# A change to a kernel

A Trainium2 kernel in raw Bass. Each change is traced through the code before it is run; then its result is given, and at the end why.

## The inputs

From the reference program:

~~~python
kernel_name = 'mk_adaln_d2_jaxref_r8_5e7a4c'
~~~

The reference program's inputs, by name, type and shape:

~~~text
L0_attn_x: float32 [8, 512, 128]
L0_attn_Wq: float32 [128, 1024]
L0_attn_Wk: float32 [128, 256]
L0_attn_Wv: float32 [128, 256]
L0_attn_Wo: float32 [1024, 128]
L0_ffn_w_gate: float32 [352, 128]
L0_ffn_w_up: float32 [352, 128]
L0_ffn_w_down: float32 [128, 352]
L0_c: float32 [8, 128]
L0_wmod: float32 [128, 768]
L1_attn_Wq: float32 [128, 128]
L1_attn_bq: float32 [128]
L1_attn_Wk: float32 [128, 128]
L1_attn_bk: float32 [128]
L1_attn_Wv: float32 [128, 128]
L1_attn_bv: float32 [128]
L1_attn_Wo: float32 [128, 128]
L1_attn_bo: float32 [128]
L1_attn_rel_bias_table: float32 [32, 16]
L1_attn_grep_W: float32 [8, 8]
L1_attn_grep_b: float32 [8]
L1_attn_grep_a: float32 [1, 16, 1, 1]
L1_ffn_w_gate: float32 [352, 128]
L1_ffn_w_up: float32 [352, 128]
L1_ffn_w_down: float32 [128, 352]
L1_c: float32 [8, 128]
L1_wmod: float32 [128, 768]
~~~

## The kernel

This version passes the check below. Parts that the changes do not touch are left out, as marked.

~~~python
from contextlib import ExitStack
import numpy as np
import concourse.bass as bass
from concourse import mybir
F32 = mybir.dt.float32
BF16 = mybir.dt.bfloat16
FP16 = mybir.dt.float16
I32 = mybir.dt.int32
ALU = mybir.AluOpType
ACT = mybir.ActivationFunctionType
X = mybir.AxisListType.X
B, L, D = 8, 512, 128
QT = L // 128
TILES = B * QT
H0, KV0, DH0 = 16, 4, 64
G0 = H0 // KV0
PAIRS = H0 // 2
LN_EPS = 1e-5
SHIFT = 1024.0
WSCALE = 1024.0
NR = 4
BLK, INNER = 16, 352
FW = 6 * D + INNER
def modulation(nc, ctx, sb, c, wmod, out_t, out_bc, ident, tag):
    with ExitStack() as ex:
        def tsb(name, shape, dt=F32):
            return ex.enter_context(nc.sbuf_tensor(f"{tag}_{name}", shape, dt))
        def psb(name, shape, dt=F32):
            return ex.enter_context(nc.psum_tensor(f"{tag}_{name}", shape, dt))
        def sem(name):
            return ex.enter_context(nc.semaphore(f"{tag}_{name}"))
        c_sb = tsb("c", [B, D])
        e_sb = tsb("e", [B, D])
        s_sb = tsb("s", [B, D])
        cT = tsb("cT", [D, B])
        cB = tsb("cB", [D, B, 128])
        w = tsb("w", [D, 6 * D])
        mag = tsb("mag", [128, B, D])
        sgn = tsb("sgn", [128, B, D])
        pT = psb("pT", [D, 512])
        pM = psb("pM", [128, 2, 512])
        loaded, exped, silu_ok, tr_ok, ct_ok = sem("loaded"), sem("exped"), sem("silu"), sem("tr"), sem("ct")
        mt_ok, bc_ok, bc_used, chain = sem("mt"), sem("bc"), sem("bcu"), sem("chain")
        block = ex.enter_context(nc.Block())
        @block.sync
        def _(sp):
            sp.dma_start(c_sb[:], c).then_inc(loaded, 16)
            sp.dma_start(w[:], wmod).then_inc(loaded, 16)
        @block.scalar
        def _(act):
            act.wait_ge(loaded, 32)
            nc.scalar.activation(e_sb[:], c_sb[:], ACT.Exp, scale=-1.0).then_inc(exped, 1)
            for b in range(B):
                act.wait_ge(bc_ok, b + 1)
                nc.scalar.activation(out_bc[:, b, :, :], pM[:, b % 2, :].rearrange("p (a d) -> p a d", d=D),
                                     ACT.Copy).then_inc(bc_used, 1)
        @block.tensor
        def _(pe):
            pe.wait_ge(silu_ok, 1)
            nc.tensor.transpose(pT[:, 0:B], s_sb[:], ident[0:B, 0:B]).then_inc(tr_ok, 1)
            pe.wait_ge(ct_ok, 2)
            for j in range(2):
                last = nc.tensor.matmul(pT[:, 64 + j * B:64 + (j + 1) * B], w[:, j * D:(j + 1) * D], cT[:],
                                        start=True, stop=True)
            last.then_inc(mt_ok, 1)
            for b in range(B):
                if b >= 2:
                    pe.wait_ge(bc_used, b - 1)
                nc.tensor.matmul(pM[:, b % 2, :], cB[:, b, :], w[:, 2 * D:6 * D],
                                 start=True, stop=True).then_inc(bc_ok, 1)
        @block.vector
        def _(dve):
            n = [0]
            def link(ins):
                n[0] += 1
                ins.then_inc(chain, 1)
                dve.wait_ge(chain, n[0])
            dve.wait_ge(exped, 1)
            link(nc.vector.tensor_scalar(e_sb[:], e_sb[:], 1.0, None, ALU.add))
            link(nc.vector.reciprocal(e_sb[:], e_sb[:]))
            nc.vector.tensor_tensor(s_sb[:], c_sb[:], e_sb[:], ALU.mult).then_inc(silu_ok, 1)
            dve.wait_ge(tr_ok, 1)
            nc.vector.tensor_copy(cT[:], pT[:, 0:B]).then_inc(ct_ok, 1)
            nc.vector.tensor_copy(cB[:], pT[:, 0:B].unsqueeze(2).to_broadcast([D, B, 128])).then_inc(ct_ok, 1)
            dve.wait_ge(mt_ok, 1)
            nc.vector.tensor_copy(out_t[:, 0, :], pT[:, 64:64 + B])
            nc.vector.tensor_scalar(out_t[:, 1, :], pT[:, 64 + B:64 + 2 * B], 1.0, None, ALU.add)
            dve.wait_ge(bc_used, B)
            nc.vector.tensor_scalar(out_bc[:, :, 2, :], out_bc[:, :, 2, :], 1.0, None, ALU.add)
            for g in (0, 3):
                link(nc.vector.tensor_scalar(sgn[:], out_bc[:, :, g, :], 0.0, 2.0, ALU.is_ge, ALU.mult))
                link(nc.vector.tensor_scalar(mag[:].bitcast(I32), out_bc[:, :, g, :].bitcast(I32), 0x7FFFFFFF, None,
                                             ALU.bitwise_and))
                link(nc.vector.tensor_scalar(mag[:], mag[:], 0.25, None, ALU.max))
                link(nc.vector.scalar_tensor_tensor(out=out_bc[:, :, g, :], in0=sgn[:], scalar=-1.0,
                                                    in1=mag[:], op0=ALU.add, op1=ALU.mult))
FIRST, LAST = -7, 66
LOOP_FROM, PERIOD, ROUNDS = 3, 16, 3
# ... lines 99 to 101 left out
        def pair(p):
            return 0 <= p < B * PAIRS
# ... lines 104 to 164 left out
def layer0_attention(nc, x_sb, modT, mod_bc, ident, ffn_w, dram):
# ... lines 166 to 177 left out
    with ExitStack() as ex:
        def sb(name, shape, dt=F32):
            return ex.enter_context(nc.sbuf_tensor(f"a0_{name}", shape, dt))
        def psb(name, shape, dt=F32):
            return ex.enter_context(nc.psum_tensor(f"a0_{name}", shape, dt))
        def sem(name):
            return ex.enter_context(nc.semaphore(f"a0_{name}"))
# ... lines 185 to 197 left out
        wo = sb("wo", [128, PAIRS, D])
# ... lines 199 to 222 left out
        wq = probs[:, 0, 0, :, :].rearrange("p h l -> p (h l)")
        wk = probs[:, 0, 1, 0, 0:KV0 * DH0]
        wv = probs[:, 0, 1, 0, KV0 * DH0:2 * KV0 * DH0]
        wmod = probs[:, 0, 2, :, :].rearrange("p h l -> p (h l)")[:, 0:6 * D]
        chosen = probs[0:B, 0, 3, :, :].rearrange("p h (b m) -> p (h b) m", m=128)
        c_sb, e_sb, s_sb = (probs[0:B, 1, 0, 0, k * D:(k + 1) * D] for k in range(3))
        mod8 = probs[0:B, 1, 1, 0, :].rearrange("p (k d) -> p k d", k=4)
        sgn, mag = (probs[0:B, 1, 2, k, 0:2 * D].rearrange("p (k d) -> p k d", k=2) for k in range(2))
        cT = probs[:, 1, 3, 0, 0:B]
# ... lines 232 to 240 left out
        ready, exped, silu_ok, tr_ok, ct_ok, mt_ok, m8_full = (
            sem(n) for n in ("ready", "exped", "silu", "tr", "ct", "mt", "m8f"))
        modT_ok, mod8_ok, chosen_ok, chain, f_quant = (sem(n) for n in ("modt", "mod8", "chosen", "chain", "fq"))
# ... lines 244 to 256 left out
        block = ex.enter_context(nc.Block())
        LO_DVE, LO_POOL = (2, 6), (0, 1, 3, 4, 5, 7)
        N_DVE, N_POOL = len(LO_DVE), len(LO_POOL)
# ... lines 260 to 552 left out
            def link(ins):
                n_link[0] += 1
                ins.then_inc(chain, 1)
                dve.wait_ge(chain, n_link[0])
# ... lines 557 to 695 left out
        def _(pool):
# ... lines 697 to 703 left out
            def item(t, it):
# ... lines 705 to 723 left out
                elif kind == "HL":
                    b = it[1]
                    t.jobs(free, job[("HT", b)], 1)
                    nc.gpsimd.tensor_tensor(hT_lo[:, b % 2, :], hT[:], hT_hi[:, b % 2, :],
                                            ALU.subtract).then_inc(ht_done, 1)
                elif kind == "L" and it[2] in LO_POOL:
                    p, i = it[1:]
# ... lines 731 to 733 left out
                    nc.gpsimd.tensor_tensor(p_lo[:, p % 2, kt, h, :], pr, pr.bitcast(BF16)[:, 1:2 * L:2],
                                            ALU.subtract).then_inc(lo_pool, 1)
                elif kind == "W":
                    b = it[1]
                    t.jobs(free, job[it], 1)
                    nc.gpsimd.tensor_tensor(x_seq(t, b), x_seq(t, b), yg[:], ALU.add).then_inc(x_done, 1)
            run(pool, item)
KB, NB = D // BLK, INNER // BLK
K_TILES = [(0, 128), (128, 128), (256, 96)]
EXPONENT = 0x7F800000
MAGIC = 1.5 * 2.0 ** 22
TIE_DOWN = 1.0 - 2.0 ** -23
TINY = 1e-12
CURVE = (2.0 ** 23 / (4.24 ** 2 - 2.12 ** 2)) ** 0.5
LIFT = float(round((2.0 ** 23 - (CURVE * 2.12) ** 2) / 2 ** 15) * 2 ** 15)
def ffn(nc, x_sb, mod_bc, ident, w_gu, w_dn, tag):
    with ExitStack() as ex:
        def sb(name, shape, dt=F32):
            return ex.enter_context(nc.sbuf_tensor(f"{tag}_{name}", shape, dt))
        def psb(name, shape):
            return ex.enter_context(nc.psum_tensor(f"{tag}_{name}", shape, F32))
        def sem(name):
            return ex.enter_context(nc.semaphore(f"{tag}_{name}"))
# ... lines 757 to 767 left out
        c1 = sb("c1", [128, QT * KB, BLK], BF16)
# ... lines 769 to 778 left out
        ps_h = psb("ps_h", [D, QT * 128])
# ... lines 780 to 786 left out
        block = ex.enter_context(nc.Block())
        def has(g):
            return 0 <= g < B
        STEPS = range(-2, B + 1)
        @block.tensor
        def _(pe):
            def gate_up(g, half):
                pe.wait_ge(hT_read, g + 1)
                if 2 * g + half >= 1:
                    pe.wait_ge(gu_read, 2 * g + half)
                for t in range(2):
                    for a in range(2):
                        last = nc.tensor.matmul(ps_gu[:, t, a, 0:INNER],
                                                hqT[:, (2 * half + t) * 128:(2 * half + t + 1) * 128],
                                                w_gu[:, a * INNER:(a + 1) * INNER], start=True, stop=True)
                last.then_inc(gu_full, 1)
            def turn(g, half):
                pe.wait_ge(q2_ok, g + 1)
                if 2 * g + half >= 1:
                    pe.wait_ge(t_read, 2 * g + half)
                for t in range(2):
                    n0 = (2 * half + t) * INNER
                    for k, (k0, rows) in enumerate(K_TILES):
                        dst = ps_t[0:rows, k // 2, (k % 2) * 256 + t * 128:(k % 2) * 256 + (t + 1) * 128]
                        last = nc.tensor.transpose(dst, q2[:].rearrange("p n k -> p (n k)")[:, n0 + k0:n0 + k0 + rows],
                                                   ident[:])
                last.then_inc(t_full, 1)
            def down(g, half):
                pe.wait_ge(t_read, 2 * g + half + 1)
                if half == 0 and g >= 1:
                    pe.wait_ge(y_read, g)
                for t in range(2):
                    for k, (k0, rows) in enumerate(K_TILES):
                        last = nc.tensor.matmul(ps_y[:, 2 * half + t, :], h2T[0:rows, k, t * 128:(t + 1) * 128],
                                                w_dn[0:rows, k, :], start=(k == 0), stop=(k == 2))
                last.then_inc(y_full, 1)
            for i in STEPS:
                if has(i):
                    gate_up(i, 1)
                if has(i - 1):
                    turn(i - 1, 0)
                    down(i - 1, 0)
                    turn(i - 1, 1)
                    down(i - 1, 1)
                if has(i + 1):
                    pe.wait_ge(q1_ok, i + 2)
                    if i + 1 >= 1:
                        pe.wait_ge(hT_read, i + 1)
                    for t in range(QT):
                        last = nc.tensor.transpose(ps_h[:, t * 128:(t + 1) * 128],
                                                   q1[:].rearrange("p n k -> p (n k)")[:, t * D:(t + 1) * D], ident[:])
                    last.then_inc(hT_full, 1)
                    gate_up(i + 1, 0)
        @block.scalar
        def _(act):
            def sigmoid(g, half):
                act.wait_ge(gu_full, 2 * g + half + 1)
                nc.scalar.activation(sig[:], ps_gu[:, :, 0, 0:INNER], ACT.Sigmoid).then_inc(sig_ok, 1)
            for i in STEPS:
                if has(i):
                    sigmoid(i, 1)
                if has(i + 1):
                    act.wait_ge(r1_ok, i + 2)
                    nc.scalar.activation(c1[:], r1[:], ACT.Square, scale=CURVE).then_inc(c1_ok, 1)
                if has(i - 1):
                    for half in range(2):
                        n = 2 * (i - 1) + half
                        act.wait_ge(t_full, n + 1)
                        if n >= 1:
                            act.wait_ge(y_full, n)
                        nc.scalar.activation(h2T[:, 0:2, :], ps_t[:, 0, :].rearrange("p (k c) -> p k c", k=2), ACT.Copy)
                        nc.scalar.activation(h2T[0:96, 2, :], ps_t[0:96, 1, 0:256], ACT.Copy).then_inc(t_read, 1)
                if has(i + 1):
                    act.wait_ge(hT_full, i + 2)
                    nc.scalar.activation(hqT[:], ps_h[:], ACT.Copy).then_inc(hT_read, 1)
                if has(i):
                    act.wait_ge(r2_ok, i + 1)
                    nc.scalar.activation(c2[:], r2[:], ACT.Square, scale=CURVE).then_inc(c2_ok, 1)
                if has(i + 1):
                    sigmoid(i + 1, 0)
                if has(i + 2):
                    act.wait_ge(rstd_ok, i + 3)
                    x = x_sb[:, QT * (i + 2):QT * (i + 3), :]
                    for t in range(QT):
                        nc.scalar.activation(xhat[:, t, :], x[:, t, :], ACT.Identity, bias=shift[:, t:t + 1],
                                             scale=rstd[:, t:t + 1]).then_inc(xhat_ok, 1)
        @block.vector
        def _(dve):
# ... lines 875 to 890 left out
            def negated_round(r, c):
                flat = "p n k -> p (n k)"
                rf, cf = r[:].rearrange(flat), c[:].rearrange(flat)
                nc.vector.scalar_tensor_tensor(out=rf, in0=cf, scalar=LIFT, in1=rf, op0=ALU.add, op1=ALU.add)
                nc.vector.drain()
                return nc.vector.scalar_tensor_tensor(out=rf, in0=cf, scalar=LIFT, in1=rf, op0=ALU.add,
                                                      op1=ALU.subtract)
            for i in STEPS:
# ... lines 899 to 912 left out
                if has(i + 1):
                    dve.wait_ge(c1_ok, i + 2)
                    negated_round(r1, c1).then_inc(n1_ok, 1)
                if has(i):
                    nc.vector.drain()
# ... lines 918 to 939 left out
        @block.gpsimd
        def _(pool):
            nc.gpsimd.memset(consts[:, 0, :], -0.5)
            nc.gpsimd.memset(consts[:, 1, :], LN_EPS)
            nc.gpsimd.memset(consts[:, 2, :], 0.0)
            nc.gpsimd.drain()
            for i in STEPS:
                if has(i - 1):
                    g = i - 1
                    pool.wait_ge(n2_ok, g + 1)
                    if g >= 1:
                        pool.wait_ge(t_full, 2 * g)
                    nc.gpsimd.tensor_tensor(q2[:], r2[:], s2[:, 1, :].unsqueeze(2).to_broadcast([128, QT * NB, BLK]),
                                            ALU.mult).then_inc(q2_ok, 1)
                if has(i + 1):
                    g = i + 1
                    pool.wait_ge(n1_ok, g + 1)
                    if g >= 1:
                        pool.wait_ge(hT_full, g)
                    nc.gpsimd.tensor_tensor(q1[:], r1[:], s1[:, 1, :].unsqueeze(2).to_broadcast([128, QT * KB, BLK]),
                                            ALU.mult).then_inc(q1_ok, 1)
                if has(i + 2):
                    g = i + 2
                    pool.wait_ge(agg, g + 1)
                    nc.gpsimd.tensor_tensor(veps[:], mv[:, :, 1], consts[:, 1, :], ALU.add)
                    nc.gpsimd.tensor_tensor(negm[:], consts[:, 2, :], mv[:, :, 0], ALU.subtract)
                    nc.gpsimd.drain()
                    if g >= 1:
                        pool.wait_ge(xhat_ok, QT * g)
                    nc.gpsimd.tensor_tensor(rstd[:], veps[:], consts[:, 0, :], ALU.pow)
                    nc.gpsimd.drain()
                    nc.gpsimd.tensor_tensor(shift[:], negm[:], rstd[:], ALU.mult).then_inc(rstd_ok, 1)
H1, DH1 = 16, 8
NBUCK = 32
NG = 2 * H1
NW = 3 * D + NG
HB = B // 2
def layer1_weights(nc, ex, mod_bc, ident, dram, tag, w_all, b_hl, wo_g, bo_hl, bias, grep_a):
    with ExitStack() as e2:
        def tsb(name, shape, dt=F32):
            return e2.enter_context(nc.sbuf_tensor(f"{tag}_{name}", shape, dt))
        w = tsb("w", [D, 4, D])
        gw = tsb("gw", [D, 8])
        gws = tsb("gws", [D, 2])
        gm = tsb("gm", [D, NG])
        mask = tsb("mask", [D, H1])
        bq = tsb("bq", [D, 1])
        gb = tsb("gb", [1, 8])
        gbs = tsb("gbs", [1, 2])
        bo = tsb("bo", [1, D])
        b_all = tsb("b_all", [1, NW])
        b_lo = tsb("b_lo", [1, NW], FP16)
        bo_g = tsb("bo_g", [1, B * D])
        bo_lo = tsb("bo_lo", [1, B * D], FP16)
        table = tsb("table", [128, NBUCK, H1])
        pt = e2.enter_context(nc.psum_tensor(f"{tag}_pt", [D, 512], F32))
        pg = e2.enter_context(nc.psum_tensor(f"{tag}_pg", [D, 512], F32))
        loaded, masked, turned, biased, b_hi_ok, lo_ok, moved = (
            e2.enter_context(nc.semaphore(f"{tag}_{n}"))
            for n in ("loaded", "masked", "turned", "biased", "bhi", "lo", "moved"))
        block = e2.enter_context(nc.Block())
        LOADS = 14
        scale = DH1 ** -0.5
        @block.sync
        def _(sp):
            loads = [(w[:, k, :], dram[n]) for k, n in enumerate(("wq", "wk", "wv", "wo"))]
            loads += [(mask[:], dram["mask"]), (bq[:], dram["bq"].rearrange("(p o) -> p o", o=1)),
                      (gb[:], dram["gb"].rearrange("(o n) -> o n", o=1)),
                      (table[:].rearrange("p n h -> p (n h)"),
                       dram["table"].rearrange("(o n) h -> o (n h)", o=1).to_broadcast([128, NBUCK * H1])),
                      (grep_a[:], dram["ga"].rearrange("a h b c -> a (h b c)").to_broadcast([128, H1])),
                      (bo[:], dram["bo"].rearrange("(o n) -> o n", o=1))]
            loads += [(b_all[:, k * D:(k + 1) * D], dram[n].rearrange("(o n) -> o n", o=1))
                      for k, n in enumerate(("bq", "bk", "bv"))]
            loads += [(gw[:], dram["gw"])]
            assert len(loads) == LOADS
            for dst, src in loads:
                sp.dma_start(dst, src).then_inc(loaded, 16)
            sp.wait_ge(lo_ok, 1)
            sp.dma_start(b_hl[1:2, :], b_lo[:]).then_inc(moved, 16)
            sp.dma_start(bo_hl[1:2, :], bo_lo[:]).then_inc(moved, 16)
            sp.wait_ge(moved, 32)
        @block.gpsimd
        def _(pool):
            pool.wait_ge(loaded, LOADS * 16)
            flat = bias[:].rearrange("p t s h -> p (t s) h")
            for rel in range(1 - B, B):
                row = -rel if rel <= 0 else NBUCK // 2 + rel
                n = B - abs(rel)
                first = rel if rel >= 0 else -rel * B
                nc.gpsimd.tensor_copy(flat[:, first:first + (n - 1) * (B + 1) + 1:B + 1, :],
                                      table[:, row:row + 1, :].to_broadcast([128, n, H1]))
        @block.vector
        def _(dve):
            dve.wait_ge(loaded, LOADS * 16)
            nc.vector.tensor_reduce(gws[:], gw[:].rearrange("p (c j) -> p c j", c=2), axis=X, op=ALU.add)
            nc.vector.tensor_reduce(gbs[:], gb[:].rearrange("p (c j) -> p c j", c=2), axis=X, op=ALU.add)
            nc.vector.drain()
            for c in range(2):
                last = nc.vector.tensor_scalar(gm[:, c * H1:(c + 1) * H1], mask[:], gws[:, c:c + 1], None, ALU.mult)
            last.then_inc(masked, 1)
            nc.vector.tensor_tensor(bo_g[:].rearrange("o (b d) -> o b d", d=D), mod_bc[0:1, :, 0, :],
                                    bo[:].unsqueeze(1).to_broadcast([1, B, D]), ALU.mult)
            dve.wait_ge(turned, 1)
            nc.vector.tensor_tensor(b_all[:, 3 * D:NW].rearrange("o (c h) -> o c h", c=2),
                                    pg[0:1, 64:64 + NG].rearrange("o (c h) -> o c h", c=2),
                                    gbs[:].unsqueeze(2).to_broadcast([1, 2, H1]), ALU.add)
            nc.vector.tensor_scalar(b_all[:, 0:D], b_all[:, 0:D], scale, None, ALU.mult)
            nc.vector.drain()
            nc.vector.tensor_copy(b_hl[0:1, :], b_all[:])
            nc.vector.tensor_copy(bo_hl[0:1, :], bo_g[:])
            nc.vector.drain()
            nc.vector.tensor_tensor(b_lo[:], b_all[:], b_hl[0:1, :], ALU.subtract)
            nc.vector.tensor_tensor(bo_lo[:], bo_g[:], bo_hl[0:1, :], ALU.subtract).then_inc(lo_ok, 1)
            nc.vector.tensor_copy(w_all[:, 3 * D:NW], pg[:, 0:NG])
            nc.vector.tensor_tensor(wo_g[:], pg[:, 2 * D:3 * D].unsqueeze(1).to_broadcast([D, B, D]),
                                    mod_bc[:, :, 0, :], ALU.mult)
        @block.scalar
        def _(act):
            act.wait_ge(turned, 1)
            nc.scalar.activation(w_all[:, 0:D], pt[:, 0:D], ACT.Copy, scale=scale)
            nc.scalar.activation(w_all[:, D:3 * D], pt[:, D:3 * D], ACT.Copy)
        @block.tensor
        def _(pe):
            pe.wait_ge(masked, 1)
            for k in range(3):
                nc.tensor.transpose(pt[:, k * D:(k + 1) * D], w[:, k, :], ident[:])
            nc.tensor.transpose(pg[:, 2 * D:3 * D], w[:, 3, :], ident[:])
            nc.tensor.matmul(pg[:, 0:NG], w[:, 0, :], gm[:], start=True, stop=True)
            nc.tensor.matmul(pg[0:1, 64:64 + NG], bq[:], gm[:], start=True, stop=True).then_inc(turned, 1)
def layer1_attention(nc, x_sb, modT, mod_bc, ident, dram):
    tag = "a1"
    with ExitStack() as ex:
        def sb(name, shape, dt=F32):
            return ex.enter_context(nc.sbuf_tensor(f"{tag}_{name}", shape, dt))
        def psb(name, shape):
            return ex.enter_context(nc.psum_tensor(f"{tag}_{name}", shape, F32))
        def sem(name):
            return ex.enter_context(nc.semaphore(f"{tag}_{name}"))
        w_all = sb("w_all", [D, NW])
        b_hl = sb("b_hl", [2, NW], FP16)
        wo_g = sb("wo_g", [D, B, D])
        bo_hl = sb("bo_hl", [2, B * D], FP16)
        ones = sb("ones", [2, 128], FP16)
        bias = sb("bias", [128, B, B, H1])
        grep_a = sb("grep_a", [128, H1])
        layer1_weights(nc, ex, mod_bc, ident, dram, tag, w_all, b_hl, wo_g, bo_hl, bias, grep_a)
# ... lines 1087 to 1119 left out
        block = ex.enter_context(nc.Block())
        def has(r):
            return 0 <= r < QT
        job = {}
        def number(*key):
            job[key] = len(job)
# ... lines 1126 to 1140 left out
        def bank_of(*key):
            return ps_r[:, job[key] % 2, :]
# ... lines 1143 to 1409 left out
def program(nc, t, out):
    with ExitStack() as ex:
        def sb(name, shape, dt=F32):
            return ex.enter_context(nc.sbuf_tensor(name, shape, dt))
        x_sb = sb("x_sb", [128, TILES, D])
        ident = sb("ident", [128, 128])
        modT = sb("modT", [D, 2, B])
        mod_bc = sb("mod_bc", [128, B, 4, D])
        ffn_w = [(sb(f"w_gu{f}", [D, 2 * INNER]), sb(f"w_dn{f}", [128, 3, D])) for f in range(2)]
# ... lines 1419 to 1422 left out
        ffn(nc, x_sb, mod_bc, ident, *ffn_w[0], "f0")
        modulation(nc, ex, sb, t["c1"], t["wmod1"], modT, mod_bc, ident, "m1")
        layer1_attention(nc, x_sb, modT, mod_bc, ident, dict(
            wq=t["wq1"], wk=t["wk1"], wv=t["wv1"], wo=t["wo1"], bq=t["bq1"], bk=t["bk1"], bv=t["bv1"], bo=t["bo1"],
            table=t["table"], gw=t["gw"], gb=t["gb"], ga=t["ga"], mask=t["mask"]))
        ffn(nc, x_sb, mod_bc, ident, *ffn_w[1], "f1")
        with ExitStack() as e2:
            stored = e2.enter_context(nc.semaphore("stored"))
            block = e2.enter_context(nc.Block())
            @block.sync
            def _(sp):
                sp.dma_start(out.rearrange("b (t p) d -> p (b t) d", p=128), x_sb[:]).then_inc(stored, 16)
                sp.wait_ge(stored, 16)
NAMES = {
    "x": "L0_attn_x", "wq0": "L0_attn_Wq", "wk0": "L0_attn_Wk", "wv0": "L0_attn_Wv", "wo0": "L0_attn_Wo",
# ... lines 1438 to 1443 left out
def tables():
# ... lines 1445 to 1447 left out
    cos = np.tile(np.cos(emb).T, (2, 1)).astype(np.float32) / np.float32(WSCALE)
    sin = np.sin(emb).T.astype(np.float32) / np.float32(WSCALE)
    sin[:DH0 // 2] *= -1
    sin = np.tile(sin, (2, 1))
    return {"ident": np.eye(128, dtype=np.float32), "cos": cos, "sin": sin,
            "mask": np.repeat(np.eye(H1, dtype=np.float32), DH1, axis=0)}
def kernel(**inputs):
# ... lines 1455 to 1458 left out
    arrays["gw"] = np.ascontiguousarray(np.tile(arrays["gw"].T, (H1, 1)))
    arrays.update(tables())
    args = {k: nc.dram_tensor(f"in_{k}", a.shape, mybir.dt.from_np(a.dtype), kind="ExternalInput").ap()
            for k, a in arrays.items()}
    out = nc.dram_tensor("out_x", (B, L, D), F32, kind="ExternalOutput").ap()
# ... lines 1464 to 1467 left out
~~~

## The check

Each version is built for the chip and then run in the instruction-level simulator with its race detector on. The run must end, and the outputs must be finite and agree with the reference within bounds. A version can fail by a data race, a semaphore race, a deadlock, NaN or inf, wrong values, a read of memory that it has not written, or a refusal by the build. The simulator fills memory that was never written with NaN and refuses most reads of bytes that still belong to an earlier tile.

## Change 1, to the kernel above

~~~diff
--- before.py
+++ after.py
@@ -19,81 +19,13 @@
 SHIFT = 1024.0
 WSCALE = 1024.0
 NR = 4
+H1, DH1 = 16, 8
+NBUCK = 32
+NG = 2 * H1
+NW = 3 * D + NG
+HB = B // 2
 BLK, INNER = 16, 352
 FW = 6 * D + INNER
-def modulation(nc, ctx, sb, c, wmod, out_t, out_bc, ident, tag):
-    with ExitStack() as ex:
-        def tsb(name, shape, dt=F32):
-            return ex.enter_context(nc.sbuf_tensor(f"{tag}_{name}", shape, dt))
-        def psb(name, shape, dt=F32):
-            return ex.enter_context(nc.psum_tensor(f"{tag}_{name}", shape, dt))
-        def sem(name):
-            return ex.enter_context(nc.semaphore(f"{tag}_{name}"))
-        c_sb = tsb("c", [B, D])
-        e_sb = tsb("e", [B, D])
-        s_sb = tsb("s", [B, D])
-        cT = tsb("cT", [D, B])
-        cB = tsb("cB", [D, B, 128])
-        w = tsb("w", [D, 6 * D])
-        mag = tsb("mag", [128, B, D])
-        sgn = tsb("sgn", [128, B, D])
-        pT = psb("pT", [D, 512])
-        pM = psb("pM", [128, 2, 512])
-        loaded, exped, silu_ok, tr_ok, ct_ok = sem("loaded"), sem("exped"), sem("silu"), sem("tr"), sem("ct")
-        mt_ok, bc_ok, bc_used, chain = sem("mt"), sem("bc"), sem("bcu"), sem("chain")
-        block = ex.enter_context(nc.Block())
-        @block.sync
-        def _(sp):
-            sp.dma_start(c_sb[:], c).then_inc(loaded, 16)
-            sp.dma_start(w[:], wmod).then_inc(loaded, 16)
-        @block.scalar
-        def _(act):
-            act.wait_ge(loaded, 32)
-            nc.scalar.activation(e_sb[:], c_sb[:], ACT.Exp, scale=-1.0).then_inc(exped, 1)
-            for b in range(B):
-                act.wait_ge(bc_ok, b + 1)
-                nc.scalar.activation(out_bc[:, b, :, :], pM[:, b % 2, :].rearrange("p (a d) -> p a d", d=D),
-                                     ACT.Copy).then_inc(bc_used, 1)
-        @block.tensor
-        def _(pe):
-            pe.wait_ge(silu_ok, 1)
-            nc.tensor.transpose(pT[:, 0:B], s_sb[:], ident[0:B, 0:B]).then_inc(tr_ok, 1)
-            pe.wait_ge(ct_ok, 2)
-            for j in range(2):
-                last = nc.tensor.matmul(pT[:, 64 + j * B:64 + (j + 1) * B], w[:, j * D:(j + 1) * D], cT[:],
-                                        start=True, stop=True)
-            last.then_inc(mt_ok, 1)
-            for b in range(B):
-                if b >= 2:
-                    pe.wait_ge(bc_used, b - 1)
-                nc.tensor.matmul(pM[:, b % 2, :], cB[:, b, :], w[:, 2 * D:6 * D],
-                                 start=True, stop=True).then_inc(bc_ok, 1)
-        @block.vector
-        def _(dve):
-            n = [0]
-            def link(ins):
-                n[0] += 1
-                ins.then_inc(chain, 1)
-                dve.wait_ge(chain, n[0])
-            dve.wait_ge(exped, 1)
-            link(nc.vector.tensor_scalar(e_sb[:], e_sb[:], 1.0, None, ALU.add))
-            link(nc.vector.reciprocal(e_sb[:], e_sb[:]))
-            nc.vector.tensor_tensor(s_sb[:], c_sb[:], e_sb[:], ALU.mult).then_inc(silu_ok, 1)
-            dve.wait_ge(tr_ok, 1)
-            nc.vector.tensor_copy(cT[:], pT[:, 0:B]).then_inc(ct_ok, 1)
-            nc.vector.tensor_copy(cB[:], pT[:, 0:B].unsqueeze(2).to_broadcast([D, B, 128])).then_inc(ct_ok, 1)
-            dve.wait_ge(mt_ok, 1)
-            nc.vector.tensor_copy(out_t[:, 0, :], pT[:, 64:64 + B])
-            nc.vector.tensor_scalar(out_t[:, 1, :], pT[:, 64 + B:64 + 2 * B], 1.0, None, ALU.add)
-            dve.wait_ge(bc_used, B)
-            nc.vector.tensor_scalar(out_bc[:, :, 2, :], out_bc[:, :, 2, :], 1.0, None, ALU.add)
-            for g in (0, 3):
-                link(nc.vector.tensor_scalar(sgn[:], out_bc[:, :, g, :], 0.0, 2.0, ALU.is_ge, ALU.mult))
-                link(nc.vector.tensor_scalar(mag[:].bitcast(I32), out_bc[:, :, g, :].bitcast(I32), 0x7FFFFFFF, None,
-                                             ALU.bitwise_and))
-                link(nc.vector.tensor_scalar(mag[:], mag[:], 0.25, None, ALU.max))
-                link(nc.vector.scalar_tensor_tensor(out=out_bc[:, :, g, :], in0=sgn[:], scalar=-1.0,
-                                                    in1=mag[:], op0=ALU.add, op1=ALU.mult))
 FIRST, LAST = -7, 66
 LOOP_FROM, PERIOD, ROUNDS = 3, 16, 3
 def pipeline():
@@ -746,7 +678,7 @@
 TINY = 1e-12
 CURVE = (2.0 ** 23 / (4.24 ** 2 - 2.12 ** 2)) ** 0.5
 LIFT = float(round((2.0 ** 23 - (CURVE * 2.12) ** 2) / 2 ** 15) * 2 ** 15)
-def ffn(nc, x_sb, mod_bc, ident, w_gu, w_dn, tag):
+def ffn(nc, x_sb, mod_bc, ident, w_gu, w_dn, tag, nxt=None):
     with ExitStack() as ex:
         def sb(name, shape, dt=F32):
             return ex.enter_context(nc.sbuf_tensor(f"{tag}_{name}", shape, dt))
@@ -788,6 +720,57 @@
         def has(g):
             return 0 <= g < B
         STEPS = range(-2, B + 1)
+        if nxt is not None:
+            dram1, modT, mod_bc1, w_all, b_hl, wo_g, bo_hl, bias, grep_a = nxt
+            c_n, sg, s_n, bo8, bo_g = (sb(n, [B, D]) for n in ("c_n", "sg", "s_n", "bo8", "bo_g"))
+            bo_hi8, bo_lo8 = sb("bo_hi8", [B, D], FP16), sb("bo_lo8", [B, D], FP16)
+            cT, wmod, m8 = sb("cT", [D, B]), sb("wmod", [D, 6 * D]), sb("m8", [B, 4, D])
+            sgn, mag, chosen = sb("sgn", [B, 2, D]), sb("mag", [B, 2, D]), sb("chosen", [B, B, 128])
+            w4, wo_t = sb("w4", [D, 4, D]), sb("wo_t", [D, D])
+            gw, gws, gm, mask = sb("gw", [D, 8]), sb("gws", [D, 2]), sb("gm", [D, NG]), sb("mask", [D, H1])
+            bq, one = sb("bq", [D, 1]), sb("one", [D, 1])
+            gb, gbs, pg_row = sb("gb", [1, 8]), sb("gbs", [1, 2]), sb("pg_row", [1, NG])
+            b_all, b_lo = sb("b_all", [1, NW]), sb("b_lo", [1, NW], FP16)
+            table = sb("table", [128, NBUCK, H1])
+            (n_loaded, sg_ok, silu_ok, cT_ok, gws_ok, gm_ok, m8_raw, m8_ok, bc_ok, wo_t_ok, b_ok, b_hi_ok, b_lo_ok,
+             bo_g_ok, bo_hi_ok, bo_lo_ok, p_full, p_read, moved, one_ok) = (
+                sem(n) for n in ("nld sg silu cT gws gm m8r m8 bc wot b bhi blo bog bohi bolo pf pr moved one").split())
+            q_scale = DH1 ** -0.5
+            LOADS = 16
+            prepared = {(0, "A"): ("cT",), (1, "B"): ("modT",), (1, "C"): ("m8",), (1, "A"): ("qkv",),
+                        (2, "B"): ("gates",), (2, "A"): ("bc", 0)}
+            for b in range(1, B):
+                prepared[3 + (b - 1) // 3, "BCA"[(b - 1) % 3]] = ("bc", b)
+            number = {}
+            for i in STEPS:
+                for place in "BCA":
+                    if (i, place) in prepared:
+                        number[i, place] = len(number)
+        else:
+            prepared, number = {}, {}
+        if nxt is not None:
+            @block.sync
+            def _(sp):
+                loads = [(c_n[:], dram1["c"]), (wmod[:], dram1["wmod"])]
+                loads += [(w4[:, k, :], dram1[n]) for k, n in enumerate(("wq", "wk", "wv", "wo"))]
+                loads += [(mask[:], dram1["mask"]), (bq[:], dram1["bq"].rearrange("(p o) -> p o", o=1)),
+                          (gb[:], dram1["gb"].rearrange("(o n) -> o n", o=1)), (gw[:], dram1["gw"]),
+                          (table[:].rearrange("p n h -> p (n h)"),
+                           dram1["table"].rearrange("(o n) h -> o (n h)", o=1).to_broadcast([128, NBUCK * H1])),
+                          (grep_a[:], dram1["ga"].rearrange("a h b c -> a (h b c)").to_broadcast([128, H1])),
+                          (bo8[:], dram1["bo"].rearrange("(o n) -> o n", o=1).to_broadcast([B, D]))]
+                loads += [(b_all[:, k * D:(k + 1) * D], dram1[n].rearrange("(o n) -> o n", o=1))
+                          for k, n in enumerate(("bq", "bk", "bv"))]
+                assert len(loads) == LOADS
+                for dst, src in loads:
+                    sp.dma_start(dst, src).then_inc(n_loaded, 16)
+                sp.wait_ge(b_lo_ok, 1)
+                sp.dma_start(b_hl[1:2, :], b_lo[:]).then_inc(moved, 16)
+                sp.wait_ge(bo_hi_ok, 1)
+                sp.dma_start(bo_hl[0:1, :].rearrange("o (b d) -> o b d", d=D), bo_hi8[:]).then_inc(moved, 16)
+                sp.wait_ge(bo_lo_ok, 1)
+                sp.dma_start(bo_hl[1:2, :].rearrange("o (b d) -> o b d", d=D), bo_lo8[:]).then_inc(moved, 16)
+                sp.wait_ge(moved, 48)
         @block.tensor
         def _(pe):
             def gate_up(g, half):
@@ -820,15 +803,49 @@
                         last = nc.tensor.matmul(ps_y[:, 2 * half + t, :], h2T[0:rows, k, t * 128:(t + 1) * 128],
                                                 w_dn[0:rows, k, :], start=(k == 0), stop=(k == 2))
                 last.then_inc(y_full, 1)
+            def prepare(i, place):
+                what = prepared.get((i, place))
+                if what is None:
+                    return
+                n = number[i, place]
+                if n >= 1:
+                    pe.wait_ge(p_read, n)
+                if what[0] == "cT":
+                    pe.wait_ge(silu_ok, 1)
+                    last = nc.tensor.transpose(ps_h[:, 0:B], s_n[:], ident[0:B, 0:B])
+                elif what[0] == "modT":
+                    for j in range(2):
+                        last = nc.tensor.matmul(ps_h[:, j * B:(j + 1) * B], wmod[:, j * D:(j + 1) * D], cT[:],
+                                                start=True, stop=True)
+                elif what[0] == "m8":
+                    last = nc.tensor.matmul(ps_h[0:B, :], cT[:], wmod[:, 2 * D:6 * D], start=True, stop=True)
+                elif what[0] == "qkv":
+                    for k in range(3):
+                        last = nc.tensor.transpose(ps_h[:, k * D:(k + 1) * D], w4[:, k, :], ident[:])
+                elif what[0] == "gates":
+                    pe.wait_ge(gm_ok, 1)
+                    nc.tensor.transpose(ps_h[:, 2 * D:3 * D], w4[:, 3, :], ident[:])
+                    nc.tensor.matmul(ps_h[:, 0:NG], w4[:, 0, :], gm[:], start=True, stop=True)
+                    last = nc.tensor.matmul(ps_h[0:1, 64:64 + NG], bq[:], gm[:], start=True, stop=True)
+                else:
+                    pe.wait_ge(m8_ok, 1)
+                    last = nc.tensor.matmul(ps_h[:], chosen[:, what[1], :], m8[:].rearrange("p k d -> p (k d)"),
+                                            start=True, stop=True)
+                last.then_inc(p_full, 1)
             for i in STEPS:
                 if has(i):
                     gate_up(i, 1)
+                prepare(i, "B")
                 if has(i - 1):
                     turn(i - 1, 0)
                     down(i - 1, 0)
                     turn(i - 1, 1)
                     down(i - 1, 1)
+                prepare(i, "C")
                 if has(i + 1):
+                    ahead = sum(k[0] < i or (k[0] == i and k[1] in "BC") for k in number)
+                    if ahead:
+                        pe.wait_ge(p_read, ahead)
                     pe.wait_ge(q1_ok, i + 2)
                     if i + 1 >= 1:
                         pe.wait_ge(hT_read, i + 1)
@@ -837,14 +854,55 @@
                                                    q1[:].rearrange("p n k -> p (n k)")[:, t * D:(t + 1) * D], ident[:])
                     last.then_inc(hT_full, 1)
                     gate_up(i + 1, 0)
+                    prepare(i, "A")
         @block.scalar
         def _(act):
             def sigmoid(g, half):
                 act.wait_ge(gu_full, 2 * g + half + 1)
                 nc.scalar.activation(sig[:], ps_gu[:, :, 0, 0:INNER], ACT.Sigmoid).then_inc(sig_ok, 1)
+            def prepare(i, place):
+                what = prepared.get((i, place))
+                if what is None:
+                    return
+                act.wait_ge(p_full, number[i, place] + 1)
+                if what[0] == "cT":
+                    nc.scalar.activation(cT[:], ps_h[:, 0:B], ACT.Copy).then_inc(p_read, 1)
+                elif what[0] == "modT":
+                    nc.scalar.activation(modT[:, 0, :], ps_h[:, 0:B], ACT.Copy)
+                    act.wait_ge(one_ok, 1)
+                    nc.scalar.activation(modT[:, 1, :], ps_h[:, B:2 * B], ACT.Identity, bias=one[:], scale=1.0
+                                         ).then_inc(p_read, 1)
+                elif what[0] == "m8":
+                    nc.scalar.activation(m8[:].rearrange("p k d -> p (k d)"), ps_h[0:B, :], ACT.Copy
+                                         ).then_inc(m8_raw, 1)
+                    act.wait_ge(m8_raw, 1)
+                    nc.scalar.drain().then_inc(p_read, 1)
+                elif what[0] == "qkv":
+                    nc.scalar.activation(w_all[:, 0:D], ps_h[:, 0:D], ACT.Copy, scale=q_scale)
+                    nc.scalar.activation(w_all[:, D:3 * D], ps_h[:, D:3 * D], ACT.Copy).then_inc(p_read, 1)
+                    act.wait_ge(gws_ok, 1)
+                    for c in range(2):
+                        last = nc.scalar.activation(gm[:, c * H1:(c + 1) * H1], mask[:], ACT.Copy,
+                                                    scale=gws[:, c:c + 1])
+                    last.then_inc(gm_ok, 1)
+                elif what[0] == "gates":
+                    nc.scalar.activation(w_all[:, 3 * D:NW], ps_h[:, 0:NG], ACT.Copy)
+                    nc.scalar.activation(wo_t[:], ps_h[:, 2 * D:3 * D], ACT.Copy).then_inc(wo_t_ok, 1)
+                    nc.scalar.activation(b_all[:, 0:D], b_all[:, 0:D], ACT.Copy, scale=q_scale)
+                    nc.scalar.activation(pg_row[:], ps_h[0:1, 64:64 + NG], ACT.Copy).then_inc(p_read, 1)
+                else:
+                    b = what[1]
+                    nc.scalar.activation(mod_bc1[:, b, :, :].rearrange("p k d -> p (k d)"), ps_h[:], ACT.Copy
+                                         ).then_inc(p_read, 1)
+                    if b == 4:
+                        act.wait_ge(b_ok, 1)
+                        nc.scalar.activation(b_hl[0:1, :], b_all[:], ACT.Copy).then_inc(b_hi_ok, 1)
+                        act.wait_ge(bo_g_ok, 1)
+                        nc.scalar.activation(bo_hi8[:], bo_g[:], ACT.Copy).then_inc(bo_hi_ok, 1)
             for i in STEPS:
                 if has(i):
                     sigmoid(i, 1)
+                prepare(i, "B")
                 if has(i + 1):
                     act.wait_ge(r1_ok, i + 2)
                     nc.scalar.activation(c1[:], r1[:], ACT.Square, scale=CURVE).then_inc(c1_ok, 1)
@@ -856,6 +914,7 @@
                             act.wait_ge(y_full, n)
                         nc.scalar.activation(h2T[:, 0:2, :], ps_t[:, 0, :].rearrange("p (k c) -> p k c", k=2), ACT.Copy)
                         nc.scalar.activation(h2T[0:96, 2, :], ps_t[0:96, 1, 0:256], ACT.Copy).then_inc(t_read, 1)
+                prepare(i, "C")
                 if has(i + 1):
                     act.wait_ge(hT_full, i + 2)
                     nc.scalar.activation(hqT[:], ps_h[:], ACT.Copy).then_inc(hT_read, 1)
@@ -864,6 +923,10 @@
                     nc.scalar.activation(c2[:], r2[:], ACT.Square, scale=CURVE).then_inc(c2_ok, 1)
                 if has(i + 1):
                     sigmoid(i + 1, 0)
+                prepare(i, "A")
+                if nxt is not None and i == -1:
+                    act.wait_ge(n_loaded, LOADS * 16)
+                    nc.scalar.activation(sg[:], c_n[:], ACT.Sigmoid).then_inc(sg_ok, 1)
                 if has(i + 2):
                     act.wait_ge(rstd_ok, i + 3)
                     x = x_sb[:, QT * (i + 2):QT * (i + 3), :]
@@ -913,6 +976,23 @@
                 if has(i + 1):
                     dve.wait_ge(c1_ok, i + 2)
                     negated_round(r1, c1).then_inc(n1_ok, 1)
+                if nxt is not None and i == 0:
+                    dve.wait_ge(n_loaded, LOADS * 16)
+                    nc.vector.tensor_reduce(gws[:], gw[:].rearrange("p (c j) -> p c j", c=2), axis=X, op=ALU.add)
+                    nc.vector.tensor_reduce(gbs[:], gb[:].rearrange("p (c j) -> p c j", c=2), axis=X, op=ALU.add
+                                            ).then_inc(gws_ok, 1)
+                if nxt is not None and i == 2:
+                    gates = m8[:, 0:4:3, :]
+                    dve.wait_ge(m8_raw, 1)
+                    nc.vector.tensor_scalar(m8[:, 2, :], m8[:, 2, :], 1.0, None, ALU.add)
+                    nc.vector.tensor_scalar(sgn[:], gates, 0.0, 2.0, ALU.is_ge, ALU.mult)
+                    nc.vector.tensor_scalar(mag[:].bitcast(I32), gates.bitcast(I32), 0x7FFFFFFF, None,
+                                            ALU.bitwise_and)
+                    nc.vector.drain()
+                    nc.vector.tensor_scalar(mag[:], mag[:], 0.25, None, ALU.max)
+                    nc.vector.drain()
+                    nc.vector.scalar_tensor_tensor(out=gates, in0=sgn[:], scalar=-1.0, in1=mag[:], op0=ALU.add,
+                                                   op1=ALU.mult).then_inc(m8_ok, 1)
                 if has(i):
                     nc.vector.drain()
                     if i >= 1:
@@ -969,105 +1049,40 @@
                     nc.gpsimd.tensor_tensor(rstd[:], veps[:], consts[:, 0, :], ALU.pow)
                     nc.gpsimd.drain()
                     nc.gpsimd.tensor_tensor(shift[:], negm[:], rstd[:], ALU.mult).then_inc(rstd_ok, 1)
-H1, DH1 = 16, 8
-NBUCK = 32
-NG = 2 * H1
-NW = 3 * D + NG
-HB = B // 2
-def layer1_weights(nc, ex, mod_bc, ident, dram, tag, w_all, b_hl, wo_g, bo_hl, bias, grep_a):
-    with ExitStack() as e2:
-        def tsb(name, shape, dt=F32):
-            return e2.enter_context(nc.sbuf_tensor(f"{tag}_{name}", shape, dt))
-        w = tsb("w", [D, 4, D])
-        gw = tsb("gw", [D, 8])
-        gws = tsb("gws", [D, 2])
-        gm = tsb("gm", [D, NG])
-        mask = tsb("mask", [D, H1])
-        bq = tsb("bq", [D, 1])
-        gb = tsb("gb", [1, 8])
-        gbs = tsb("gbs", [1, 2])
-        bo = tsb("bo", [1, D])
-        b_all = tsb("b_all", [1, NW])
-        b_lo = tsb("b_lo", [1, NW], FP16)
-        bo_g = tsb("bo_g", [1, B * D])
-        bo_lo = tsb("bo_lo", [1, B * D], FP16)
-        table = tsb("table", [128, NBUCK, H1])
-        pt = e2.enter_context(nc.psum_tensor(f"{tag}_pt", [D, 512], F32))
-        pg = e2.enter_context(nc.psum_tensor(f"{tag}_pg", [D, 512], F32))
-        loaded, masked, turned, biased, b_hi_ok, lo_ok, moved = (
-            e2.enter_context(nc.semaphore(f"{tag}_{n}"))
-            for n in ("loaded", "masked", "turned", "biased", "bhi", "lo", "moved"))
-        block = e2.enter_context(nc.Block())
-        LOADS = 14
-        scale = DH1 ** -0.5
-        @block.sync
-        def _(sp):
-            loads = [(w[:, k, :], dram[n]) for k, n in enumerate(("wq", "wk", "wv", "wo"))]
-            loads += [(mask[:], dram["mask"]), (bq[:], dram["bq"].rearrange("(p o) -> p o", o=1)),
-                      (gb[:], dram["gb"].rearrange("(o n) -> o n", o=1)),
-                      (table[:].rearrange("p n h -> p (n h)"),
-                       dram["table"].rearrange("(o n) h -> o (n h)", o=1).to_broadcast([128, NBUCK * H1])),
-                      (grep_a[:], dram["ga"].rearrange("a h b c -> a (h b c)").to_broadcast([128, H1])),
-                      (bo[:], dram["bo"].rearrange("(o n) -> o n", o=1))]
-            loads += [(b_all[:, k * D:(k + 1) * D], dram[n].rearrange("(o n) -> o n", o=1))
-                      for k, n in enumerate(("bq", "bk", "bv"))]
-            loads += [(gw[:], dram["gw"])]
-            assert len(loads) == LOADS
-            for dst, src in loads:
-                sp.dma_start(dst, src).then_inc(loaded, 16)
-            sp.wait_ge(lo_ok, 1)
-            sp.dma_start(b_hl[1:2, :], b_lo[:]).then_inc(moved, 16)
-            sp.dma_start(bo_hl[1:2, :], bo_lo[:]).then_inc(moved, 16)
-            sp.wait_ge(moved, 32)
-        @block.gpsimd
-        def _(pool):
-            pool.wait_ge(loaded, LOADS * 16)
-            flat = bias[:].rearrange("p t s h -> p (t s) h")
-            for rel in range(1 - B, B):
-                row = -rel if rel <= 0 else NBUCK // 2 + rel
-                n = B - abs(rel)
-                first = rel if rel >= 0 else -rel * B
-                nc.gpsimd.tensor_copy(flat[:, first:first + (n - 1) * (B + 1) + 1:B + 1, :],
-                                      table[:, row:row + 1, :].to_broadcast([128, n, H1]))
-        @block.vector
-        def _(dve):
-            dve.wait_ge(loaded, LOADS * 16)
-            nc.vector.tensor_reduce(gws[:], gw[:].rearrange("p (c j) -> p c j", c=2), axis=X, op=ALU.add)
-            nc.vector.tensor_reduce(gbs[:], gb[:].rearrange("p (c j) -> p c j", c=2), axis=X, op=ALU.add)
-            nc.vector.drain()
-            for c in range(2):
-                last = nc.vector.tensor_scalar(gm[:, c * H1:(c + 1) * H1], mask[:], gws[:, c:c + 1], None, ALU.mult)
-            last.then_inc(masked, 1)
-            nc.vector.tensor_tensor(bo_g[:].rearrange("o (b d) -> o b d", d=D), mod_bc[0:1, :, 0, :],
-                                    bo[:].unsqueeze(1).to_broadcast([1, B, D]), ALU.mult)
-            dve.wait_ge(turned, 1)
-            nc.vector.tensor_tensor(b_all[:, 3 * D:NW].rearrange("o (c h) -> o c h", c=2),
-                                    pg[0:1, 64:64 + NG].rearrange("o (c h) -> o c h", c=2),
-                                    gbs[:].unsqueeze(2).to_broadcast([1, 2, H1]), ALU.add)
-            nc.vector.tensor_scalar(b_all[:, 0:D], b_all[:, 0:D], scale, None, ALU.mult)
-            nc.vector.drain()
-            nc.vector.tensor_copy(b_hl[0:1, :], b_all[:])
-            nc.vector.tensor_copy(bo_hl[0:1, :], bo_g[:])
-            nc.vector.drain()
-            nc.vector.tensor_tensor(b_lo[:], b_all[:], b_hl[0:1, :], ALU.subtract)
-            nc.vector.tensor_tensor(bo_lo[:], bo_g[:], bo_hl[0:1, :], ALU.subtract).then_inc(lo_ok, 1)
-            nc.vector.tensor_copy(w_all[:, 3 * D:NW], pg[:, 0:NG])
-            nc.vector.tensor_tensor(wo_g[:], pg[:, 2 * D:3 * D].unsqueeze(1).to_broadcast([D, B, D]),
-                                    mod_bc[:, :, 0, :], ALU.mult)
-        @block.scalar
-        def _(act):
-            act.wait_ge(turned, 1)
-            nc.scalar.activation(w_all[:, 0:D], pt[:, 0:D], ACT.Copy, scale=scale)
-            nc.scalar.activation(w_all[:, D:3 * D], pt[:, D:3 * D], ACT.Copy)
-        @block.tensor
-        def _(pe):
-            pe.wait_ge(masked, 1)
-            for k in range(3):
-                nc.tensor.transpose(pt[:, k * D:(k + 1) * D], w[:, k, :], ident[:])
-            nc.tensor.transpose(pg[:, 2 * D:3 * D], w[:, 3, :], ident[:])
-            nc.tensor.matmul(pg[:, 0:NG], w[:, 0, :], gm[:], start=True, stop=True)
-            nc.tensor.matmul(pg[0:1, 64:64 + NG], bq[:], gm[:], start=True, stop=True).then_inc(turned, 1)
-def layer1_attention(nc, x_sb, modT, mod_bc, ident, dram):
+                if nxt is None:
+                    continue
+                if i == -1:
+                    pool.wait_ge(sg_ok, 1)
+                    nc.gpsimd.tensor_tensor(s_n[:], c_n[:], sg[:], ALU.mult).then_inc(silu_ok, 1)
+                    nc.gpsimd.memset(one[:], 1.0).then_inc(one_ok, 1)
+                    nc.gpsimd.drain()
+                    nc.gpsimd.tensor_copy(chosen[:], ident[0:B, 0:B].unsqueeze(2).to_broadcast([B, B, 128]))
+                if 0 <= i < 3:
+                    flat = bias[:].rearrange("p t s h -> p (t s) h")
+                    for rel in range(1 - B + 5 * i, 6 - B + 5 * i):
+                        row = -rel if rel <= 0 else NBUCK // 2 + rel
+                        n = B - abs(rel)
+                        first = rel if rel >= 0 else -rel * B
+                        nc.gpsimd.tensor_copy(flat[:, first:first + (n - 1) * (B + 1) + 1:B + 1, :],
+                                              table[:, row:row + 1, :].to_broadcast([128, n, H1]))
+                if i == 3:
+                    pool.wait_ge(wo_t_ok, 1)
+                    pool.wait_ge(p_read, number[2, "B"] + 1)
+                    nc.gpsimd.tensor_tensor(b_all[:, 3 * D:NW].rearrange("o (c h) -> o c h", c=2),
+                                            pg_row[:].rearrange("o (c h) -> o c h", c=2),
+                                            gbs[:].unsqueeze(2).to_broadcast([1, 2, H1]), ALU.add).then_inc(b_ok, 1)
+                    pool.wait_ge(m8_ok, 1)
+                    nc.gpsimd.tensor_tensor(bo_g[:], m8[:, 0, :], bo8[:], ALU.mult).then_inc(bo_g_ok, 1)
+                if i == 4:
+                    pool.wait_ge(b_hi_ok, 1)
+                    nc.gpsimd.tensor_tensor(b_lo[:], b_all[:], b_hl[0:1, :], ALU.subtract).then_inc(b_lo_ok, 1)
+                    pool.wait_ge(bo_hi_ok, 1)
+                    nc.gpsimd.tensor_tensor(bo_lo8[:], bo_g[:], bo_hi8[:], ALU.subtract).then_inc(bo_lo_ok, 1)
+                if i == 6:
+                    pool.wait_ge(p_read, len(number))
+                    nc.gpsimd.tensor_tensor(wo_g[:], wo_t[:].unsqueeze(1).to_broadcast([D, B, D]),
+                                            mod_bc1[:, :, 0, :], ALU.mult)
+def layer1_attention(nc, x_sb, modT, ident, w_all, b_hl, wo_g, bo_hl, bias, grep_a):
     tag = "a1"
     with ExitStack() as ex:
         def sb(name, shape, dt=F32):
@@ -1076,14 +1091,7 @@
             return ex.enter_context(nc.psum_tensor(f"{tag}_{name}", shape, F32))
         def sem(name):
             return ex.enter_context(nc.semaphore(f"{tag}_{name}"))
-        w_all = sb("w_all", [D, NW])
-        b_hl = sb("b_hl", [2, NW], FP16)
-        wo_g = sb("wo_g", [D, B, D])
-        bo_hl = sb("bo_hl", [2, B * D], FP16)
         ones = sb("ones", [2, 128], FP16)
-        bias = sb("bias", [128, B, B, H1])
-        grep_a = sb("grep_a", [128, H1])
-        layer1_weights(nc, ex, mod_bc, ident, dram, tag, w_all, b_hl, wo_g, bo_hl, bias, grep_a)
         stats = sb("stats", [128, 2, B, 6])
         mv = sb("mv", [128, 2, B, 2])
         veps = sb("veps", [128, B])
@@ -1420,12 +1428,20 @@
             x=t["x"], ident=t["ident"], c=t["c0"], wmod=t["wmod0"], wq=t["wq0"], wk=t["wk0"], wv=t["wv0"],
             wo=t["wo0"], cos=t["cos"], sin=t["sin"],
             ffn=[(t["wg0"], t["wu0"], t["wd0"]), (t["wg1"], t["wu1"], t["wd1"])]))
-        ffn(nc, x_sb, mod_bc, ident, *ffn_w[0], "f0")
-        modulation(nc, ex, sb, t["c1"], t["wmod1"], modT, mod_bc, ident, "m1")
-        layer1_attention(nc, x_sb, modT, mod_bc, ident, dict(
-            wq=t["wq1"], wk=t["wk1"], wv=t["wv1"], wo=t["wo1"], bq=t["bq1"], bk=t["bk1"], bv=t["bv1"], bo=t["bo1"],
-            table=t["table"], gw=t["gw"], gb=t["gb"], ga=t["ga"], mask=t["mask"]))
-        ffn(nc, x_sb, mod_bc, ident, *ffn_w[1], "f1")
+        mod_bc1 = sb("mod_bc1", [128, B, 4, D])
+        w_all = sb("w_all", [D, NW])
+        b_hl = sb("b_hl", [2, NW], FP16)
+        wo_g = sb("wo_g", [D, B, D])
+        bo_hl = sb("bo_hl", [2, B * D], FP16)
+        bias = sb("bias", [128, B, B, H1])
+        grep_a = sb("grep_a", [128, H1])
+        dram1 = dict(c=t["c1"], wmod=t["wmod1"], wq=t["wq1"], wk=t["wk1"], wv=t["wv1"], wo=t["wo1"], bq=t["bq1"],
+                     bk=t["bk1"], bv=t["bv1"], bo=t["bo1"], table=t["table"], gw=t["gw"], gb=t["gb"], ga=t["ga"],
+                     mask=t["mask"])
+        ffn(nc, x_sb, mod_bc, ident, *ffn_w[0], "f0",
+            (dram1, modT, mod_bc1, w_all, b_hl, wo_g, bo_hl, bias, grep_a))
+        layer1_attention(nc, x_sb, modT, ident, w_all, b_hl, wo_g, bo_hl, bias, grep_a)
+        ffn(nc, x_sb, mod_bc1, ident, *ffn_w[1], "f1")
         with ExitStack() as e2:
             stored = e2.enter_context(nc.semaphore("stored"))
             block = e2.enter_context(nc.Block())
~~~

### Trace

1. Hunks in order.
- Constants `H1..HB` move above `ffn`; `modulation` is deleted, with its PSUM tensors and semaphores.
- `ffn` gains `nxt`, about 30 SBUF tensors, 20 semaphores, and the dicts `prepared` and `number`.
- A sync block issues 16 loads and 3 late copies.
- PE, ACT: `prepare` at places B, C, A, all through `ps_h`. PE also waits `p_read >= ahead`.
- ACT: `sg` at i = -1. DVE: `gws`/`gbs` at i = 0, `m8` gates at i = 2.
- Pool: `s_n`, `one`, `chosen` at -1; `bias` at 0..2; `b_all`, `bo_g` at 3; `b_lo`, `bo_lo8` at 4; `wo_g` at 6.
- `layer1_weights` is deleted; `program` allocates its outputs and `mod_bc1`.

2. Numbering. Walking "BCA": (0,A)=0 cT, (1,B)=1 modT, (1,C)=2 m8, (1,A)=3 qkv, (2,B)=4 gates, (2,A)=5 bc0, 3B/3C/3A=6,7,8, 4B/4C/4A=9,10,11, 5B=12. Length is 13. All A places have i <= 4, so PE's `prepare(i, "A")` inside `has(i + 1)` reaches each one. ACT uses the same order, one `p_read` per item: 13.

3. Is `ps_h` overwritten while ACT reads it? (0,A) follows `gate_up(1, 0)`, which waits `hT_read >= 2`, so the `hqT` copy is done. (1,B) waits `p_read >= 1`; (1,C) waits 2. The transposes at i = 1 have `ahead` = 1+2 = 3. (1,A) follows `hT_read >= 3`. At i = 2, `ahead` = 4+1 = 5; at i = 3 it is 8; at i = 5 it is 13. Each overwrite of the bank has its reader's count ahead of it, so no bank conflict arises either.

4. ACT's reads of more than one instruction (modT, qkv, gates) increment `p_read` on the last one. The Trainium skill's PSUM page calls the ScalarE queue strict FIFO, and the last increment comes on the last read. For m8 the increment sits on a drain after `act.wait_ge(m8_raw, 1)`, so the write has landed.

5. Start of the chain. ACT at -1 waits `n_loaded >= 256`. The list is 2+4+4+3+3 = 16 loads, all of them counted, so no partial count can pass. `sg` then precedes its wait for `rstd_ok >= 2`; Pool does `rstd` for g = 1 before `wait_ge(sg_ok, 1)`. Neither waits in the wrong order. `s_n = c * sigmoid(c)` is silu. PE's first read of `wmod` is ordered through `sg_ok`, `silu_ok`.

6. `chosen` has no increment. Who orders PE's read at (2,A)? Pool writes it at i = -1; at i = 0 comes a drain, and PE has met `q1_ok >= 4`, incremented by later Pool instructions, before (2,A). That closes it. Values: `chosen[p,b,m] = ident[p,b]`, so the [8,128] by [8,512] product yields row b on 128 partitions, 512 fp32, one bank.

7. DVE gates. It waits `m8_raw`; `m8[:, 2, :]` gets 1 added, while `m8[:, 0:4:3, :]` is planes 0 and 3, disjoint. `sgn` and `mag` are followed by a drain, then max, another drain, then the in-place write with `m8_ok`. Every RAW pair has a drain. The formula equals the old one. PE waits `m8_ok` before every bc item.

8. Gate weights. `gws_ok` rides the second reduce. ACT waits it, writes `gm`, then `gm_ok`; PE waits that. `scale=gws[:, c:c + 1]` with Copy: the ScalarE page gives scale as an immediate or a per-partition pointer, so the operand is a [128,1] column of the legal kind. `bias=one[:]` with Identity waits `one_ok`.
The two fp32 matmuls after the transpose use `start=True` on columns 0:32 and 64:96 in one bank. `first_mm` clears bits, not data, and nothing accumulates, so the columns survive.

9. `b_all`. Loads fill 0:384. ACT scales 0:128 in place, then `pg_row` with `p_read` = 5. Pool at i = 3 waits 5, adds `gbs` (ordered through ACT's `gws_ok` wait) into 384:416, increments `b_ok`. ACT at b = 4 waits `b_ok` and reads all 416; its own scaled part is complete, since Pool's `p_read` wait came between. Pool's `b_lo` waits `b_hi_ok`. `bo_g` waits `m8_ok`; `bo_lo8` waits `bo_hi_ok`. No stale read appears.

10. Deadlock at (4,B)? ACT waits for Pool's i = 3 tail. Pool's i = 3 needs `n1_ok` 5 (c1 from ACT i = 3), `hT_full` 4, `xhat_ok` 20 (ACT i = 2) and `wo_t_ok` from (2,B). All lie earlier on ACT, and ACT's own i = 3 ending already needed `rstd_ok` 6. Pool at 4 waits `b_hi_ok`, `bo_hi_ok` from ACT (4,B), whose `p_full` 10 needs only PE (4,B) after `p_read` 9. Pool at 6 waits 13, met at (5,B). No cycle in the printed waits.

11. Place C: ACT waits `p_full` 3 after both `t_read` increments of i = 1; PE's `down(0, 1)` needs only those, so it reaches C. At (2,A) PE waits `m8_ok`, whose DVE position needs `c1_ok` 4, issued earlier by ACT. DVE lines 899 to 912 and 918 to 939 are left out; no printed line makes them depend on a later PE action.

12. Bias. i = 0: rel -7..-3; i = 1: -2..2; i = 2: 3..7. All 15 diagonals are written, and `table` is ordered through `sg_ok`. `wo_g` reads `wo_t` after `wo_t_ok` and all of `mod_bc1` after `p_read` 13.

13. Late DMAs. `b_hl[1:2]` waits `b_lo_ok`, and both bo copies wait their producers; `moved >= 48` counts all three. Destination `[1, 8, 128]` takes `[8, 128]`: 1024 elements both sides in the same b,d order, with destination partition from dim 0 and later dims inside its row, as the DMA page demands. The ranks differ by a unit dimension. The Trainium skill does not say whether a builder refuses that; it stays the residual risk.

14. Space and lifetime. `ps_h` is reused, so PSUM does not grow. New persistent SBUF is mainly 16 KiB for `mod_bc1`; it is allocated after layer 0 returns. `ffn` grows by roughly 21 KiB of temporaries. The hidden sizes of layer 1 prevent a total. Layer 1's signature drops `mod_bc` and `dram`; its body lines 1087 to 1119 and 1143 to 1409 are left out. The second `ffn` rightly takes `mod_bc1`, and with `nxt=None` every `prepare` returns and `ahead` is 0.

15. Weighing. No certain fault was found. The riskiest new access is PE's repeated write of `ps_h` between transposed groups, closed by `pe.wait_ge(p_read, ahead)` and the `hT_read` wait in `gate_up`. Remaining doubt is a build refusal over the [1,8,128] copy or over space. The forecast is a pass.

Verdict before the run: it passes the check (chance of passing: 80 in 100).

### Result

The version passed the check. It also gave the right result on a Trainium2 chip.

## Why change 1 passed

A near version deadlocked:

~~~text
DeadlockException: Deadlock detected!
simulate(): machine quiescent with 19 timeline(s) still parked — deadlock:
  core 0 I-10343: parked on SemWait { wait: SyncWait { sync_type: semaphore, id: 190, ant_name: Some("f0_blo"), wait_mode: sem_ge_imm, wait_value: Some(1), wait_reg: None }, receive_overhead_ns: 0 }
  core 0 I-10369: parked on SemWait { wait: SyncWait { sync_type: semaphore, id: 195, ant_name: Some("f0_pr"), wait_mode: sem_ge_imm, wait_value: Some(1), wait_reg: None }, receive_overhead_ns: 12 }
[cut]
~~~

From that version to this one:

~~~diff
--- before.py
+++ after.py
@@ -844,5 +844,5 @@
                 prepare(i, "C")
                 if has(i + 1):
-                    ahead = sum(k <= (i, "B") or k[0] == i and k[1] == "C" for k in number)
+                    ahead = sum(k[0] < i or (k[0] == i and k[1] in "BC") for k in number)
                     if ahead:
                         pe.wait_ge(p_read, ahead)
@@ -895,8 +895,7 @@
                     nc.scalar.activation(mod_bc1[:, b, :, :].rearrange("p k d -> p (k d)"), ps_h[:], ACT.Copy
                                          ).then_inc(p_read, 1)
-                    if b == 1:
+                    if b == 4:
                         act.wait_ge(b_ok, 1)
                         nc.scalar.activation(b_hl[0:1, :], b_all[:], ACT.Copy).then_inc(b_hi_ok, 1)
-                    if b == 4:
                         act.wait_ge(bo_g_ok, 1)
                         nc.scalar.activation(bo_hi8[:], bo_g[:], ACT.Copy).then_inc(bo_hi_ok, 1)
@@ -1073,8 +1072,9 @@
                                             pg_row[:].rearrange("o (c h) -> o c h", c=2),
                                             gbs[:].unsqueeze(2).to_broadcast([1, 2, H1]), ALU.add).then_inc(b_ok, 1)
+                    pool.wait_ge(m8_ok, 1)
+                    nc.gpsimd.tensor_tensor(bo_g[:], m8[:, 0, :], bo8[:], ALU.mult).then_inc(bo_g_ok, 1)
+                if i == 4:
                     pool.wait_ge(b_hi_ok, 1)
                     nc.gpsimd.tensor_tensor(b_lo[:], b_all[:], b_hl[0:1, :], ALU.subtract).then_inc(b_lo_ok, 1)
-                    pool.wait_ge(m8_ok, 1)
-                    nc.gpsimd.tensor_tensor(bo_g[:], m8[:, 0, :], bo8[:], ALU.mult).then_inc(bo_g_ok, 1)
                     pool.wait_ge(bo_hi_ok, 1)
                     nc.gpsimd.tensor_tensor(bo_lo8[:], bo_g[:], bo_hi8[:], ALU.subtract).then_inc(bo_lo_ok, 1)
~~~

The riskiest place is PE's wait before the `hT` transposes. It must count only items already issued. `ahead = sum(k[0] < i or (k[0] == i and k[1] in "BC") for k in number)` does so: 0 at i = 0, then 3 at i = 1 and 5 at i = 2.

The near version used `k <= (i, "B")`. Tuples compare letters alphabetically, so `(0, "A")` counts at i = 0 and `ahead` is 1. But `prepare(0, "A")` comes later on the same PE queue, so `p_read` cannot rise. The message shows this: `I-10369` is parked on `f0_pr` with `wait_value: Some(1)`. The message does not name the engine; PE at i = 0 is likely. The wait of `I-10343` on `f0_blo` is likely SP's `b_lo_ok` wait, a consequence.

A second cycle lay behind it, not run. With `if b == 1:`, ACT at (3, "B") waits `b_ok`. Pool at i = 3 raises it only after `n1_ok` reaches 5, which needs the `c1` that ACT issues after (3, "B"). At `b == 4`, ACT is at (4, "B"), past that `c1`.

The deciding rule comes from the code: a queue must not wait for an increment that depends on its own later instruction.

The trace in hindsight. The forecast was right. Steps 2 and 3 decided it: they fixed the "BCA" order and the counts 3, 5, 8 and 13 for `ahead`, which recount correctly. Step 3 did not write out i = 0, where the near version stopped; the count there is 0. Step 10 closed the other cycle, at (4,B), with the right numbers: `n1_ok` 5, `hT_full` 4, `xhat_ok` 20. 

The result settles the doubts of steps 13 and 14: the build takes the `[1, 8, 128]` copy, and the space suffices. Step 11 rested in part on left-out DVE lines, and step 14 on left-out sizes and on the left-out body of layer 1.

To carry over. When extra work is woven into a queue's loop and a wait counts the items ahead of it, recount at the first trip that has an item and check that the comparison follows issue order ("BCA" here), not alphabetical order. Then check that no engine waits for a result that needs its own later instruction.
